# A change to a kernel

A Trainium2 kernel in Tile for eight cores. Each change is traced through the code before it is run; then its result is given, and at the end why.

## The inputs

From the reference program:

~~~python
kernel_name = 'mk_seq_postln_d1_jaxref_r8_1ed4a5'
~~~

The reference program's inputs, by name, type and shape, before any split over the cores:

~~~text
L0_attn_u: bfloat16 [32, 256, 128]
L0_attn_a_params: bfloat16 [64]
L0_attn_B_w: bfloat16 [128, 128]
L0_attn_C_w: bfloat16 [128, 128]
L0_attn_D: bfloat16 [128]
L0_ffn_router_w: bfloat16 [128, 8]
L0_ffn_router_b: bfloat16 [8]
L0_ffn_sw1: bfloat16 [128, 256]
L0_ffn_sb1: bfloat16 [256]
L0_ffn_sw2: bfloat16 [256, 128]
L0_ffn_sb2: bfloat16 [128]
L0_ffn_rw1: bfloat16 [8, 128, 256]
L0_ffn_rb1: bfloat16 [8, 256]
L0_ffn_rw2: bfloat16 [8, 256, 128]
L0_ffn_rb2: bfloat16 [8, 128]
~~~

## The kernel

This version passes the check below.

~~~python
import math
import ml_dtypes
import numpy as np
from concourse import bass, libnrt, mybir
BF = mybir.dt.bfloat16
F32 = mybir.dt.float32
ALU = mybir.AluOpType
ACTF = mybir.ActivationFunctionType
AX = mybir.AxisListType
ET = mybir.EngineType
NB = 4
S = 256
D = 128
H = 256
E = 8
NCH = 2
EPS = 1e-5
def input_shard_spec():
    return {"L0_attn_u": (("core_a", "core_b", "hbm"), None, None)}
def _hi_lo(x):
    hi = x.astype(ml_dtypes.bfloat16)
    lo = (x - hi.astype(np.float64)).astype(ml_dtypes.bfloat16)
    return hi, lo
def _constants():
    n = np.arange(128)
    k = np.arange(64)
    f = np.zeros((128, 128))
    f[:64] = np.sqrt(2 / 128) * np.cos(2 * np.pi * np.outer(k, n) / 128)
    f[64:] = -np.sqrt(2 / 128) * np.sin(2 * np.pi * np.outer(k, n) / 128)
    f[0] = np.sqrt(1 / 128)
    f[64] = np.sqrt(1 / 128) * (-1.0) ** n
    jf = np.concatenate([f[64:], -f[:64]], 0)
    ft = np.concatenate([f.T, jf.T], 1)
    fhi, flo = _hi_lo(ft)
    sine = np.zeros((128, 128))
    sine[:63] = -2 * np.sin(2 * np.pi * np.outer(np.arange(1, 64), np.arange(128) % 64) / 128)
    shi, slo = _hi_lo(sine)
    ident = np.eye(128).astype(ml_dtypes.bfloat16)
    cen = (np.eye(128) - 1 / 128).astype(ml_dtypes.bfloat16)
    first = np.concatenate([shi, slo, ident], 1)
    second = np.concatenate([fhi, flo, cen], 1)
    return np.ascontiguousarray(first), np.ascontiguousarray(second)
def kernel(tc, ins, outs):
    nc = tc.nc
    out = outs[0]
    g = lambda k: ins[k]
    c1_np, c2_np = _constants()
    c1_d = nc.inline_tensor(c1_np, name="const_first")
    c2_d = nc.inline_tensor(c2_np, name="const_second")
    with (
        tc.sbuf_pool(name="keep", bufs=1) as keep,
        tc.sbuf_pool(name="work", bufs=3) as work,
        tc.psum_pool(name="ps", bufs=8) as psp,
    ):
        every = [keep.tile([128, 8, 512], BF, name=f"every{c}") for c in range(NCH)]
        mine = [keep.tile([128, 4, 128], BF, name=f"mine{c}") for c in range(NCH)]
        with tc.collective(
            replica_groups=[list(range(8))],
            shared_outs=[t[:] for t in every],
            sems=NCH,
        ) as cc:
            _body(tc, nc, g, c1_d, c2_d, keep, work, psp, every, mine, cc, out)
def _ps(psp, shape, dt=F32):
    return psp.tile(shape, dt, tag="ps", name="ps")
def _body(tc, nc, g, c1_d, c2_d, keep, work, psp, every, mine, cc, out):
    mm = nc.tensor.matmul
    warm = keep.tile([128, 1], F32, name="warm")
    nc.vector.memset(warm[:], 0.0)
    a_sb = keep.tile([128, 1], BF, name="a_sb")
    nc.vector.memset(a_sb[:], 0.0)
    c1 = keep.tile([128, 384], BF, name="c1")
    nc.scalar.dma_start(out=c1[:], in_=c1_d[:, :])
    c2 = keep.tile([128, 640], BF, name="c2")
    nc.scalar.dma_start(out=c2[:], in_=c2_d[:, :])
    nc.scalar.activation(warm[:], warm[:], ACTF.Sin)
    nc.sync.dma_start(out=a_sb[0:64, :], in_=g("L0_attn_a_params").rearrange("(p o) -> p o", o=1))
    u = g("L0_attn_u")
    u_sb = [keep.tile([128, 2, 2, 128], BF, name=f"u{c}") for c in range(NCH)]
    for c in range(NCH):
        nc.sync.dma_start(
            out=u_sb[c][:],
            in_=u[2 * c : 2 * c + 2].rearrange("b (p j) d -> p b (j d)", j=2),
        )
    b_sb = keep.tile([128, 128], BF, name="b_sb")
    nc.gpsimd.dma_start(out=b_sb[:], in_=g("L0_attn_B_w")[:, :])
    cw_sb = keep.tile([128, 128], BF, name="cw_sb")
    nc.gpsimd.dma_start(out=cw_sb[:], in_=g("L0_attn_C_w")[:, :])
    d_sb = keep.tile([128, 1], BF, name="d_sb")
    nc.gpsimd.dma_start(out=d_sb[:], in_=g("L0_attn_D").rearrange("(p o) -> p o", o=1))
    tt = keep.tile([128, S], F32, name="tt")
    nc.gpsimd.iota(tt[:], pattern=[[1, S]], base=0, channel_multiplier=0, allow_small_or_imprecise_dtypes=True)
    nc.vector.tensor_scalar(tt[:], tt[:], -2.0 / math.pi, None, op0=ALU.mult)
    sw1 = keep.tile([128, H], BF, name="sw1")
    nc.sync.dma_start(out=sw1[:], in_=g("L0_ffn_sw1")[:, :])
    rw1 = keep.tile([128, E, H], BF, name="rw1")
    rw2 = keep.tile([128, E, 2, 128], BF, name="rw2")
    sw2 = keep.tile([128, 2, 128], BF, name="sw2")
    sb1 = keep.tile([128, 2], BF, name="sb1")
    rb1 = keep.tile([128, E, 2], BF, name="rb1")
    rw = keep.tile([128, E], BF, name="rw")
    rb = keep.tile([128, E], BF, name="rb")
    nc.sync.dma_start(out=sb1[:], in_=g("L0_ffn_sb1").rearrange("(p j) -> p j", j=2))
    nc.sync.dma_start(out=rb1[:], in_=g("L0_ffn_rb1").rearrange("e (p j) -> p e j", j=2))
    nc.gpsimd.dma_start(out=rw[:], in_=g("L0_ffn_router_w")[:, :])
    nc.gpsimd.dma_start(out=rb[:], in_=g("L0_ffn_router_b").rearrange("(o e) -> o e", o=1).broadcast_to([128, E]))
    for h in range(2):
        es = slice(4 * h, 4 * h + 4)
        nc.sync.dma_start(out=rw1[:, es], in_=g("L0_ffn_rw1")[es].rearrange("e d h -> d e h"))
    nc.sync.dma_start(out=sw2[:], in_=g("L0_ffn_sw2").rearrange("(p j) d -> p j d", j=2))
    for h in range(2):
        es = slice(4 * h, 4 * h + 4)
        nc.sync.dma_start(out=rw2[:, es], in_=g("L0_ffn_rw2")[es].rearrange("e (p j) d -> p e j d", j=2))
    rmat = keep.tile([128, 4, 128], BF, name="rmat")
    nc.gpsimd.memset(rmat[:], 0.0)
    for blk in range(4):
        nc.gpsimd.dma_start(out=rmat[32 * blk : 32 * blk + 8, blk, :], in_=g("L0_ffn_rb2")[:, :])
        nc.gpsimd.dma_start(
            out=rmat[32 * blk + 8 : 32 * blk + 9, blk, :],
            in_=g("L0_ffn_sb2").rearrange("(o d) -> o d", o=1),
        )
    wt = [keep.tile([128, 4, 32], BF, name=f"wt{c}") for c in range(NCH)]
    for c in range(NCH):
        nc.gpsimd.memset(wt[c][:], 0.0)
        nc.gpsimd.memset(wt[c][:, :, 8:9], 1.0)
    ones = keep.tile([128, 128], BF, name="ones")
    nc.gpsimd.memset(ones[:], 1.0 / 128)
    epsv = keep.tile([128, 1], F32, name="epsv")
    nc.gpsimd.memset(epsv[:], EPS)
    half = keep.tile([128, 8], F32, name="half")
    nc.gpsimd.memset(half[:, 0:4], 0.5)
    nc.gpsimd.memset(half[:, 4:8], -0.5)
    hpi = keep.tile([128, 1], F32, name="hpi")
    nc.gpsimd.memset(hpi[:], math.pi / 2)
    ident = c1[:, 256:384]
    cen = c2[:, 512:640]
    om_ps = _ps(psp, [128, 1])
    mm(om_ps[:], lhsT=c1[:, 0:128], rhs=a_sb[:], start=True, stop=False)
    mm(om_ps[:], lhsT=c1[:, 128:256], rhs=a_sb[:], start=False, stop=True)
    om = keep.tile([128, 1], F32, name="om")
    nc.vector.tensor_copy(om[:], om_ps[:])
    q = keep.tile([128, 1], F32, name="q")
    nc.vector.tensor_scalar(q[:], om[:], om[:], 1.0, op0=ALU.mult, op1=ALU.add)
    nc.gpsimd.tensor_tensor(q[:], q[:], half[:, 0:1], op=ALU.pow)
    nc.vector.tensor_scalar(q[:], q[:], 1.0, None, op0=ALU.add)
    nc.vector.reciprocal(q[:], q[:])
    x = keep.tile([128, 1], F32, name="x")
    nc.vector.tensor_tensor(x[:], om[:], q[:], op=ALU.mult)
    at = keep.tile([128, 1], F32, name="at")
    nc.scalar.activation(at[:], x[:], ACTF.Arctan)
    big = 1.5 * 2.0**23
    nt = keep.tile([128, S], F32, name="nt")
    nc.vector.tensor_scalar(nt[:], tt[:], at[:], big, op0=ALU.mult, op1=ALU.add)
    nc.vector.tensor_scalar(nt[:], nt[:], big, None, op0=ALU.subtract)
    ph = keep.tile([128, S], F32, name="ph")
    nc.vector.scalar_tensor_tensor(ph[:], tt[:], at[:], nt[:], op0=ALU.mult, op1=ALU.subtract)
    ph2 = keep.tile([128, S], F32, name="ph2")
    nc.vector.scalar_tensor_tensor(ph2[:], ph[:], -1.0, ph[:], op0=ALU.mult, op1=ALU.max)
    cs = keep.tile([128, 2, S], F32, name="cs")
    tp = 2 * math.pi * (1 - 2.0**-22)
    nc.scalar.activation(cs[:, 1], ph[:], ACTF.Sin, scale=tp)
    nc.scalar.activation(cs[:, 0], ph2[:], ACTF.Sin, scale=-tp, bias=hpi[:])
    nc.scalar.activation(warm[:], cs[:, 0, 0:1], ACTF.Square)
    nc.scalar.activation(warm[:], warm[:], ACTF.Abs_reciprocal_sqrt, bias=epsv[:])
    fb_ps = _ps(psp, [128, 256])
    mm(fb_ps[:], lhsT=b_sb[:], rhs=c2[:, 0:256], start=True, stop=False)
    mm(fb_ps[:], lhsT=b_sb[:], rhs=c2[:, 256:512], start=False, stop=True)
    fb = keep.tile([128, 256], BF, name="fb")
    nc.vector.tensor_copy(fb[:], fb_ps[:])
    uT = [keep.tile([128, S], BF, name=f"uT{b}") for b in range(NB)]
    def load_uT(b):
        t_ps = _ps(psp, [128, 2, 128], BF)
        for j in range(2):
            nc.tensor.transpose(t_ps[:, j], u_sb[b // 2][:, b % 2, j], ident)
        nc.scalar.copy(uT[b][:].rearrange("d (p j) -> d j p", j=2), t_ps[:])
    load_uT(0)
    load_uT(1)
    ct_ps = _ps(psp, [128, 128], BF)
    nc.tensor.transpose(ct_ps[:], cw_sb[:], ident)
    ct = keep.tile([128, 128], BF, name="ct")
    nc.scalar.copy(ct[:], ct_ps[:])
    m_ps = _ps(psp, [128, 2, 128])
    for i in range(2):
        mm(m_ps[:, i], lhsT=c2[:, 128 * i : 128 * i + 128], rhs=ct[:], start=i == 0, stop=False, skip_group_check=True)
        mm(m_ps[:, i], lhsT=c2[:, 256 + 128 * i : 384 + 128 * i], rhs=ct[:], start=False, stop=True, skip_group_check=True)
    msum = keep.tile([128, 2], F32, name="msum")
    nc.vector.tensor_reduce(msum[:], m_ps[:], axis=AX.X, op=ALU.add)
    nc.vector.tensor_scalar(msum[:], msum[:], 1.0 / 128, None, op0=ALU.mult)
    mt = keep.tile([128, 2, 128], BF, name="mt")
    for i in range(2):
        nc.vector.tensor_scalar(mt[:, i], m_ps[:, i], msum[:, i : i + 1], None, op0=ALU.subtract)
    d1 = keep.tile([128, 1], F32, name="d1")
    nc.vector.tensor_scalar(d1[:], d_sb[:], 1.0, None, op0=ALU.add)
    amat = keep.tile([128, 128], BF, name="amat")
    nc.vector.tensor_scalar(amat[:], cen, d1[:], None, op0=ALU.mult)
    x1T = [keep.tile([128, 2, 2, 128], BF, name=f"x1T{c}") for c in range(NCH)]
    def ssm(b):
        v_ps = _ps(psp, [128, 2, S])
        for i in range(2):
            mm(v_ps[:, i], lhsT=fb[:, 128 * i : 128 * i + 128], rhs=uT[b][:], start=i == 0, stop=True, skip_group_check=True)
        w = work.tile([128, 2, S], F32, name="w")
        nc.vector.tensor_tensor(w[:], v_ps[:], cs[:], op=ALU.mult)
        st = work.tile([128, S], F32, name="st")
        nc.vector.tensor_tensor_scan(st[:], w[:, 0], w[:, 1], 0.0, op0=ALU.add, op1=ALU.add)
        gt = work.tile([128, 2, S], BF, name="gt")
        eng = nc.vector if b < 2 else nc.gpsimd
        eng.tensor_tensor(gt[:], st[:].unsqueeze(1).broadcast_to([128, 2, S]), cs[:], op=ALU.mult)
        return gt
    def ln1_chunk0(b, gt):
        z_ps = _ps(psp, [128, S])
        mm(z_ps[:], lhsT=amat[:], rhs=uT[b][:], start=True, stop=False)
        mm(z_ps[:], lhsT=mt[:, 0], rhs=gt[:, 0], start=False, stop=False)
        mm(z_ps[:], lhsT=mt[:, 1], rhs=gt[:, 1], start=False, stop=True)
        sq = work.tile([128, S], BF, name="sq")
        nc.scalar.activation(sq[:], z_ps[:], ACTF.Square)
        var_ps = _ps(psp, [128, S])
        mm(var_ps[:], lhsT=ones[:], rhs=sq[:], start=True, stop=True)
        std = work.tile([128, S], F32, name="std")
        nc.scalar.activation(std[:], var_ps[:], ACTF.Abs_reciprocal_sqrt, bias=epsv[:])
        nc.vector.tensor_tensor(
            x1T[b // 2][:, b % 2],
            z_ps[:].rearrange("d (p j) -> d j p", j=2),
            std[:].rearrange("d (p j) -> d j p", j=2),
            op=ALU.mult,
        )
    def ln1_chunk1(gts):
        z_ps = _ps(psp, [128, 4, 128])
        for k in range(4):
            b, j = divmod(k, 2)
            tok = lambda ap: ap.rearrange("s (p j) -> s j p", j=2)[:, j]
            mm(z_ps[:, k], lhsT=tok(uT[2 + b][:]), rhs=amat[:], start=k == 0, stop=False, skip_group_check=True)
            mm(z_ps[:, k], lhsT=tok(gts[b][:, 0]), rhs=mt[:, 0], start=False, stop=False, skip_group_check=True)
            mm(z_ps[:, k], lhsT=tok(gts[b][:, 1]), rhs=mt[:, 1], start=False, stop=True, skip_group_check=True)
        x1 = work.tile([128, 4, 128], BF, name="x1")
        layernorm(z_ps, x1)
        t_ps = _ps(psp, [128, 4, 128], BF)
        for k in range(4):
            nc.tensor.transpose(t_ps[:, k], x1[:, k], ident)
        nc.vector.tensor_copy(x1T[1][:].rearrange("d b j p -> d (b j) p"), t_ps[:])
    def layernorm(z, o):
        st6 = work.tile([128, 4, 6], F32, name="st6")
        mv = work.tile([128, 4, 2], F32, name="mv")
        for k in range(4):
            nc.vector.bn_stats(st6[:, k], z[:, k])
        for k in range(4):
            nc.vector.bn_aggr(mv[:, k], st6[:, k])
        rs = work.tile([128, 4], F32, name="rs")
        nc.vector.tensor_scalar(rs[:], mv[:, :, 1], EPS, None, op0=ALU.add)
        nc.gpsimd.tensor_tensor(rs[:], rs[:], half[:, 4:8], op=ALU.pow)
        for k in range(4):
            nc.vector.tensor_scalar(
                o[:, k], z[:, k], mv[:, k, 0:1], rs[:, k : k + 1], op0=ALU.subtract, op1=ALU.mult
            )
    def route(c):
        x1f = x1T[c][:].rearrange("d b j p -> d (b j) p")
        lg_ps = _ps(psp, [128, 4, E])
        for k in range(4):
            mm(lg_ps[:, k], lhsT=x1f[:, k], rhs=rw[:], start=k == 0, stop=True, skip_group_check=True)
        lg = work.tile([128, 4, E], F32, name="lg")
        nc.vector.tensor_tensor(lg[:], lg_ps[:], rb[:].unsqueeze(1).broadcast_to([128, 4, E]), op=ALU.add)
        m8 = work.tile([128, 4, 8], F32, name="m8")
        for k in range(4):
            nc.vector.max(m8[:, k], lg[:, k])
        ex = work.tile([128, 4, E], F32, name="ex")
        nc.vector.tensor_tensor(ex[:], lg[:], m8[:, :, 0:1].broadcast_to([128, 4, E]), op=ALU.subtract)
        nc.scalar.activation(ex[:], ex[:], ACTF.Tanh, scale=0.5)
        den = work.tile([128, 4, E], F32, name="den")
        nc.vector.tensor_scalar(den[:], ex[:], -1.0, 1.0, op0=ALU.mult, op1=ALU.add)
        nc.vector.tensor_scalar(ex[:], ex[:], 1.0, None, op0=ALU.add)
        nc.vector.reciprocal(den[:], den[:])
        nc.vector.tensor_tensor(ex[:], ex[:], den[:], op=ALU.mult)
        zs = work.tile([128, 4], F32, name="zs")
        nc.vector.tensor_reduce(zs[:], ex[:], axis=AX.X, op=ALU.add)
        nc.vector.reciprocal(zs[:], zs[:])
        mk = work.tile([128, 4, E], F32, name="mk")
        nc.vector.tensor_tensor(mk[:], lg[:], m8[:, :, 1:2].broadcast_to([128, 4, E]), op=ALU.is_ge)
        nc.vector.tensor_tensor(mk[:], mk[:], ex[:], op=ALU.mult)
        nc.vector.tensor_tensor(wt[c][:, :, 0:8], mk[:], zs[:].unsqueeze(2).broadcast_to([128, 4, E]), op=ALU.mult)
        wT_ps = _ps(psp, [128, 128], BF)
        nc.tensor.transpose(wT_ps[:], wt[c][:].rearrange("p k e -> p (k e)"), ident)
        wT = work.tile([128, 128], BF, name="wT")
        nc.vector.tensor_copy(wT[:], wT_ps[:])
        return wT
    def ffn(c):
        wT = route(c)
        x1f = x1T[c][:].rearrange("d b j p -> d (b j) p")
        x1a = x1T[c][:].rearrange("d b j p -> d (b j p)")
        z2 = _ps(psp, [128, 4, 128])
        for k in range(4):
            mm(z2[:, k], lhsT=x1f[:, k], rhs=ident, start=k == 0, stop=False, skip_group_check=True)
        for e in [0, 1, 2, 3, 4, 5, 6, 7, 8]:
            w1 = rw1[:, e] if e < 8 else sw1[:]
            w1 = w1.rearrange("d (q j) -> d j q", j=2)
            b1 = rb1[:, e] if e < 8 else sb1[:]
            w2 = rw2[:, e] if e < 8 else sw2[:]
            h = work.tile([128, 2, 4, 128], BF, name="h")
            for j in range(2):
                h_ps = _ps(psp, [128, 512])
                mm(h_ps[:], lhsT=w1[:, j], rhs=x1a, start=True, stop=True)
                nc.scalar.activation(
                    h[:, j].rearrange("p k t -> p (k t)"), h_ps[:], ACTF.Gelu, bias=b1[:, j : j + 1]
                )
            if e == 8:
                for k in range(4):
                    for j in range(2):
                        mm(z2[:, k], lhsT=h[:, j, k], rhs=w2[:, j], start=False, stop=(j == 1), skip_group_check=True)
                continue
            eo = _ps(psp, [128, 4, 128])
            for k in range(4):
                for j in range(2):
                    mm(eo[:, k], lhsT=h[:, j, k], rhs=w2[:, j], start=(k == 0 and j == 0), stop=(j == 1), skip_group_check=True)
            xw = work.tile([128, 4, 128], BF, name="xw")
            nc.vector.tensor_tensor(xw[:], eo[:], wt[c][:, :, e : e + 1].broadcast_to([128, 4, 128]), op=ALU.mult)
            mm(z2[:].rearrange("p k d -> p (k d)"), lhsT=ident, rhs=xw[:].rearrange("p k d -> p (k d)"), start=False, stop=False, skip_group_check=True)
            if e == 0:
                mm(z2[:].rearrange("p k d -> p (k d)"), lhsT=wT[:], rhs=rmat[:].rearrange("p k d -> p (k d)"), start=False, stop=False, skip_group_check=True)
        layernorm(z2, mine[c])
    def finish(c):
        src = mine[c][:].rearrange("p k d -> p (k d)")
        o = out.rearrange("(r b) (p j) d -> p r b (j d)", r=8, j=2)
        for arm in tc.SwitchCoreId([ET.Pool, ET.SP], n=128):
            rank = arm.logical % 8
            base = arm.logical - rank
            phys0 = libnrt.logical_to_physical_core_id(base, arm.node_id_4)
            pa0 = libnrt.PhysicalAddress.from_phys(phys0, node_id=arm.node_id_4)
            if rank == 0:
                cc.wait_entry_barrier(synchronizes=[every[c][:]])
                total = sum(
                    bin(libnrt.get_dma_mask_from_physical(libnrt.logical_to_physical_core_id(base + r, arm.node_id_4), phys0)).count("1")
                    for r in range(1, 8)
                )
                nc.sync.dma_start(out=o[:, 0, 2 * c : 2 * c + 2], in_=src.rearrange("p (b x) -> p b x", b=2))
                cc.wait_inc(cc.sems[c], total, acquire=[every[c][:]])
                for r in range(1, 8):
                    nc.sync.dma_start(
                        out=o[:, r, 2 * c : 2 * c + 2],
                        in_=every[c][:, r].rearrange("p (b x) -> p b x", b=2),
                    )
            else:
                cc.remote_dma(
                    every[c][:, rank],
                    src,
                    remote_sem=cc.sems[c],
                    pid=pa0.pnc,
                    routing_id=pa0.rid,
                    dma_engine_mask=libnrt.get_dma_mask_from_physical(int(arm) % 128, phys0),
                )
    for b in range(2):
        ln1_chunk0(b, ssm(b))
    nc.scalar.activation(warm[:], x1T[0][:, 1, 1, 0:1], ACTF.Gelu)
    load_uT(2)
    load_uT(3)
    ffn(0)
    ln1_chunk1([ssm(2), ssm(3)])
    finish(0)
    ffn(1)
    finish(1)
~~~

## The check

Each version is built for the chip and then run in the instruction-level simulator with its race detector on. The run must end, and the outputs must be finite and agree with the reference within bounds. A version can fail by a data race, a semaphore race, a deadlock, NaN or inf, wrong values, a read of memory that it has not written, or a refusal by the build. The simulator fills memory that was never written with NaN and refuses most reads of bytes that still belong to an earlier tile. Tile gives a tile its slot at its first write; tiles of one tag take their slots in the order in which the code first writes them, while other ready work may be reordered; a deadlock over slots is found when the kernel is built. The race detector takes semaphore waits and drains, with what follows from them, as order. Queue order serves between TensorE's matmuls and transposes, except in the row-tile case below; on another engine it does not order a compute instruction's write after an earlier compute instruction's read, whatever the distance. It also counts as data races, when nothing orders them, two engines on one PSUM bank and 32-partition quadrant, reads included; two matmuls from different row tiles of one tiling mode into one bank and quadrant; and two Pool instructions in which different Q7 cores both read or both write the same 16 partitions, the cores being counted from each operand's start partition. A wait on an engine's compute instruction covers its earlier compute instructions. Most reads of SBUF or PSUM bytes last written under another tensor's name are refused, padding included.

## Change 1, to the kernel above

~~~diff
--- before.py
+++ after.py
@@ -13,7 +13,6 @@
 D = 128
 H = 256
 E = 8
-NCH = 2
 EPS = 1e-5
 def input_shard_spec():
     return {"L0_attn_u": (("core_a", "core_b", "hbm"), None, None)}
@@ -31,291 +30,342 @@
     f[64] = np.sqrt(1 / 128) * (-1.0) ** n
     jf = np.concatenate([f[64:], -f[:64]], 0)
     ft = np.concatenate([f.T, jf.T], 1)
-    fhi, flo = _hi_lo(ft)
     sine = np.zeros((128, 128))
     sine[:63] = -2 * np.sin(2 * np.pi * np.outer(np.arange(1, 64), np.arange(128) % 64) / 128)
     shi, slo = _hi_lo(sine)
     ident = np.eye(128).astype(ml_dtypes.bfloat16)
-    cen = (np.eye(128) - 1 / 128).astype(ml_dtypes.bfloat16)
+    v = -np.ones(128) / np.sqrt(128)
+    v[127] += 1
+    refl = np.eye(128) - 2 * np.outer(v, v) / (v @ v)
+    q = (np.eye(128) - 1 / 128) @ refl
+    q[:, 127] = 0
+    hz = refl.copy()
+    hz[:, 127] = 0
+    hhi, hlo = _hi_lo(hz)
     first = np.concatenate([shi, slo, ident], 1)
-    second = np.concatenate([fhi, flo, cen], 1)
-    return np.ascontiguousarray(first), np.ascontiguousarray(second)
+    second = np.concatenate([ft, q, np.eye(128)], 1).astype(np.float32)
+    third = np.concatenate([hhi, hlo, hz.T.astype(ml_dtypes.bfloat16)], 1)
+    return [np.ascontiguousarray(a) for a in (first, second, third)]
 def kernel(tc, ins, outs):
     nc = tc.nc
-    out = outs[0]
-    g = lambda k: ins[k]
-    c1_np, c2_np = _constants()
-    c1_d = nc.inline_tensor(c1_np, name="const_first")
-    c2_d = nc.inline_tensor(c2_np, name="const_second")
+    consts = [nc.inline_tensor(a, name=f"const{i}") for i, a in enumerate(_constants())]
     with (
         tc.sbuf_pool(name="keep", bufs=1) as keep,
         tc.sbuf_pool(name="work", bufs=3) as work,
-        tc.psum_pool(name="ps", bufs=8) as psp,
+        tc.sbuf_pool(name="hid", bufs=10) as hid,
+        tc.psum_pool(name="ph", bufs=2) as psh,
+        tc.psum_pool(name="pz", bufs=2) as psz,
+        tc.psum_pool(name="pm", bufs=2) as psm,
     ):
-        every = [keep.tile([128, 8, 512], BF, name=f"every{c}") for c in range(NCH)]
-        mine = [keep.tile([128, 4, 128], BF, name=f"mine{c}") for c in range(NCH)]
+        widths = [3, 1]
+        every = [keep.tile([128, 8, 256 * w], BF, name=f"every{c}") for c, w in enumerate(widths)]
+        mine = [keep.tile([128, w, 2, 128], BF, name=f"mine{c}") for c, w in enumerate(widths)]
         with tc.collective(
             replica_groups=[list(range(8))],
             shared_outs=[t[:] for t in every],
-            sems=NCH,
+            sems=2,
         ) as cc:
-            _body(tc, nc, g, c1_d, c2_d, keep, work, psp, every, mine, cc, out)
-def _ps(psp, shape, dt=F32):
-    return psp.tile(shape, dt, tag="ps", name="ps")
-def _body(tc, nc, g, c1_d, c2_d, keep, work, psp, every, mine, cc, out):
+            _body(tc, nc, ins, consts, keep, work, hid, psh, psz, psm, every, mine, cc, outs[0])
+def _body(tc, nc, ins, consts, keep, work, hid, psh, psz, psm, every, mine, cc, out):
+    g = lambda k: ins[k]
     mm = nc.tensor.matmul
-    warm = keep.tile([128, 1], F32, name="warm")
+    def gm(o, lhsT, rhs, start, stop=True):
+        mm(o, lhsT=lhsT, rhs=rhs, start=start, stop=stop, skip_group_check=True)
+    def pm(shape, dt=F32):
+        return psm.tile(shape, dt, tag="m", name="m")
+    def sb(shape, dt, name):
+        return keep.tile(shape, dt, name=name)
+    a_sb = sb([128, 1], BF, "a_sb")
+    nc.vector.memset(a_sb[:], 0.0)
+    warm = sb([128, 1], F32, "warm")
     nc.vector.memset(warm[:], 0.0)
-    a_sb = keep.tile([128, 1], BF, name="a_sb")
-    nc.vector.memset(a_sb[:], 0.0)
-    c1 = keep.tile([128, 384], BF, name="c1")
-    nc.scalar.dma_start(out=c1[:], in_=c1_d[:, :])
-    c2 = keep.tile([128, 640], BF, name="c2")
-    nc.scalar.dma_start(out=c2[:], in_=c2_d[:, :])
+    half = sb([128, 4], F32, "half")
+    nc.vector.memset(half[:, 0:2], 0.5)
+    nc.vector.memset(half[:, 2:4], -0.5)
+    epsv = sb([128, 1], F32, "epsv")
+    nc.vector.memset(epsv[:], EPS)
+    hpi = sb([128, 1], F32, "hpi")
+    nc.vector.memset(hpi[:], math.pi / 2)
+    ones = sb([128, 128], BF, "ones")
+    nc.vector.memset(ones[:], 1.0 / 128)
+    onesf = sb([128, 128], F32, "onesf")
+    nc.vector.memset(onesf[:], 1.0)
+    tt = sb([128, S], F32, "tt")
+    nc.gpsimd.iota(tt[:], pattern=[[1, S]], base=0, channel_multiplier=0, allow_small_or_imprecise_dtypes=True)
+    nc.vector.tensor_scalar(tt[:], tt[:], -2.0 / math.pi, None, op0=ALU.mult)
+    c1 = sb([128, 384], BF, "c1")
+    nc.scalar.dma_start(out=c1[:], in_=consts[0][:, :])
+    c2 = sb([128, 512], F32, "c2")
+    nc.scalar.dma_start(out=c2[:], in_=consts[1][:, :])
+    c3 = sb([128, 384], BF, "c3")
+    nc.scalar.dma_start(out=c3[:], in_=consts[2][:, :])
     nc.scalar.activation(warm[:], warm[:], ACTF.Sin)
     nc.sync.dma_start(out=a_sb[0:64, :], in_=g("L0_attn_a_params").rearrange("(p o) -> p o", o=1))
     u = g("L0_attn_u")
-    u_sb = [keep.tile([128, 2, 2, 128], BF, name=f"u{c}") for c in range(NCH)]
-    for c in range(NCH):
+    u_sb = [sb([128, 2, 2, 128], BF, f"u{c}") for c in range(2)]
+    def load_u(c):
         nc.sync.dma_start(
             out=u_sb[c][:],
             in_=u[2 * c : 2 * c + 2].rearrange("b (p j) d -> p b (j d)", j=2),
         )
-    b_sb = keep.tile([128, 128], BF, name="b_sb")
-    nc.gpsimd.dma_start(out=b_sb[:], in_=g("L0_attn_B_w")[:, :])
-    cw_sb = keep.tile([128, 128], BF, name="cw_sb")
+    load_u(0)
+    b_sb = sb([128, 128], BF, "b_sb")
+    nc.sync.dma_start(out=b_sb[:], in_=g("L0_attn_B_w")[:, :])
+    cw_sb = sb([128, 128], BF, "cw_sb")
     nc.gpsimd.dma_start(out=cw_sb[:], in_=g("L0_attn_C_w")[:, :])
-    d_sb = keep.tile([128, 1], BF, name="d_sb")
+    d_sb = sb([128, 1], BF, "d_sb")
     nc.gpsimd.dma_start(out=d_sb[:], in_=g("L0_attn_D").rearrange("(p o) -> p o", o=1))
-    tt = keep.tile([128, S], F32, name="tt")
-    nc.gpsimd.iota(tt[:], pattern=[[1, S]], base=0, channel_multiplier=0, allow_small_or_imprecise_dtypes=True)
-    nc.vector.tensor_scalar(tt[:], tt[:], -2.0 / math.pi, None, op0=ALU.mult)
-    sw1 = keep.tile([128, H], BF, name="sw1")
-    nc.sync.dma_start(out=sw1[:], in_=g("L0_ffn_sw1")[:, :])
-    rw1 = keep.tile([128, E, H], BF, name="rw1")
-    rw2 = keep.tile([128, E, 2, 128], BF, name="rw2")
-    sw2 = keep.tile([128, 2, 128], BF, name="sw2")
-    sb1 = keep.tile([128, 2], BF, name="sb1")
-    rb1 = keep.tile([128, E, 2], BF, name="rb1")
-    rw = keep.tile([128, E], BF, name="rw")
-    rb = keep.tile([128, E], BF, name="rb")
-    nc.sync.dma_start(out=sb1[:], in_=g("L0_ffn_sb1").rearrange("(p j) -> p j", j=2))
-    nc.sync.dma_start(out=rb1[:], in_=g("L0_ffn_rb1").rearrange("e (p j) -> p e j", j=2))
-    nc.gpsimd.dma_start(out=rw[:], in_=g("L0_ffn_router_w")[:, :])
-    nc.gpsimd.dma_start(out=rb[:], in_=g("L0_ffn_router_b").rearrange("(o e) -> o e", o=1).broadcast_to([128, E]))
+    wraw = sb([128, 9, H], BF, "wraw")
+    rwraw = sb([128, E], BF, "rwraw")
+    w1t = sb([128, 9, H], BF, "w1t")
+    rwt = sb([128, 2, E], BF, "rwt")
+    nc.sync.dma_start(out=wraw[:, 0:4], in_=g("L0_ffn_rw1")[0:4].rearrange("e d h -> d e h"))
+    nc.sync.dma_start(out=rwraw[:], in_=g("L0_ffn_router_w")[:, :])
+    nc.sync.dma_start(out=wraw[:, 4:8], in_=g("L0_ffn_rw1")[4:8].rearrange("e d h -> d e h"))
+    nc.sync.dma_start(out=wraw[:, 8], in_=g("L0_ffn_sw1")[:, :])
+    nc.vector.memset(rwt[:], 0.0)
+    nc.sync.dma_start(out=w1t[127:128, 0:8], in_=g("L0_ffn_rb1").rearrange("(o e) h -> o e h", o=1))
+    nc.sync.dma_start(out=rwt[127:128, 0], in_=g("L0_ffn_router_b").rearrange("(o h) -> o h", o=1))
+    nc.sync.dma_start(out=w1t[127:128, 8], in_=g("L0_ffn_sb1").rearrange("(o h) -> o h", o=1))
+    load_u(1)
+    w2 = sb([128, 9, 2, 128], BF, "w2")
     for h in range(2):
         es = slice(4 * h, 4 * h + 4)
-        nc.sync.dma_start(out=rw1[:, es], in_=g("L0_ffn_rw1")[es].rearrange("e d h -> d e h"))
-    nc.sync.dma_start(out=sw2[:], in_=g("L0_ffn_sw2").rearrange("(p j) d -> p j d", j=2))
-    for h in range(2):
-        es = slice(4 * h, 4 * h + 4)
-        nc.sync.dma_start(out=rw2[:, es], in_=g("L0_ffn_rw2")[es].rearrange("e (p j) d -> p e j d", j=2))
-    rmat = keep.tile([128, 4, 128], BF, name="rmat")
+        nc.sync.dma_start(out=w2[:, es], in_=g("L0_ffn_rw2")[es].rearrange("e (p j) d -> p e j d", j=2))
+    nc.sync.dma_start(out=w2[:, 8], in_=g("L0_ffn_sw2").rearrange("(p j) d -> p j d", j=2))
+    rmat = sb([128, 128], BF, "rmat")
     nc.gpsimd.memset(rmat[:], 0.0)
-    for blk in range(4):
-        nc.gpsimd.dma_start(out=rmat[32 * blk : 32 * blk + 8, blk, :], in_=g("L0_ffn_rb2")[:, :])
-        nc.gpsimd.dma_start(
-            out=rmat[32 * blk + 8 : 32 * blk + 9, blk, :],
-            in_=g("L0_ffn_sb2").rearrange("(o d) -> o d", o=1),
-        )
-    wt = [keep.tile([128, 4, 32], BF, name=f"wt{c}") for c in range(NCH)]
-    for c in range(NCH):
-        nc.gpsimd.memset(wt[c][:], 0.0)
-        nc.gpsimd.memset(wt[c][:, :, 8:9], 1.0)
-    ones = keep.tile([128, 128], BF, name="ones")
-    nc.gpsimd.memset(ones[:], 1.0 / 128)
-    epsv = keep.tile([128, 1], F32, name="epsv")
-    nc.gpsimd.memset(epsv[:], EPS)
-    half = keep.tile([128, 8], F32, name="half")
-    nc.gpsimd.memset(half[:, 0:4], 0.5)
-    nc.gpsimd.memset(half[:, 4:8], -0.5)
-    hpi = keep.tile([128, 1], F32, name="hpi")
-    nc.gpsimd.memset(hpi[:], math.pi / 2)
+    nc.sync.dma_start(out=rmat[0:8, :], in_=g("L0_ffn_rb2")[:, :])
+    nc.sync.dma_start(out=rmat[8:9, :], in_=g("L0_ffn_sb2").rearrange("(o h) -> o h", o=1))
+    x1T = [sb([128, 2, 128], BF, f"x1T{b}") for b in range(NB)]
+    wt = [sb([128, 2, 128], BF, f"wt{b}") for b in range(NB)]
     ident = c1[:, 256:384]
-    cen = c2[:, 512:640]
-    om_ps = _ps(psp, [128, 1])
-    mm(om_ps[:], lhsT=c1[:, 0:128], rhs=a_sb[:], start=True, stop=False)
-    mm(om_ps[:], lhsT=c1[:, 128:256], rhs=a_sb[:], start=False, stop=True)
-    om = keep.tile([128, 1], F32, name="om")
+    fT, qf, identf = c2[:, 0:256], c2[:, 256:384], c2[:, 384:512]
+    hhi, hlo, hr = c3[:, 0:128], c3[:, 128:256], c3[:, 256:384]
+    om_ps = pm([128, 1])
+    gm(om_ps[:], c1[:, 0:128], a_sb[:], True, False)
+    gm(om_ps[:], c1[:, 128:256], a_sb[:], False)
+    om = sb([128, 1], F32, "om")
     nc.vector.tensor_copy(om[:], om_ps[:])
-    q = keep.tile([128, 1], F32, name="q")
+    q = sb([128, 1], F32, "q")
     nc.vector.tensor_scalar(q[:], om[:], om[:], 1.0, op0=ALU.mult, op1=ALU.add)
     nc.gpsimd.tensor_tensor(q[:], q[:], half[:, 0:1], op=ALU.pow)
     nc.vector.tensor_scalar(q[:], q[:], 1.0, None, op0=ALU.add)
     nc.vector.reciprocal(q[:], q[:])
-    x = keep.tile([128, 1], F32, name="x")
+    x = sb([128, 1], F32, "x")
     nc.vector.tensor_tensor(x[:], om[:], q[:], op=ALU.mult)
-    at = keep.tile([128, 1], F32, name="at")
+    at = sb([128, 1], F32, "at")
     nc.scalar.activation(at[:], x[:], ACTF.Arctan)
     big = 1.5 * 2.0**23
-    nt = keep.tile([128, S], F32, name="nt")
+    nt = sb([128, S], F32, "nt")
     nc.vector.tensor_scalar(nt[:], tt[:], at[:], big, op0=ALU.mult, op1=ALU.add)
     nc.vector.tensor_scalar(nt[:], nt[:], big, None, op0=ALU.subtract)
-    ph = keep.tile([128, S], F32, name="ph")
+    ph = sb([128, S], F32, "ph")
     nc.vector.scalar_tensor_tensor(ph[:], tt[:], at[:], nt[:], op0=ALU.mult, op1=ALU.subtract)
-    ph2 = keep.tile([128, S], F32, name="ph2")
+    ph2 = sb([128, S], F32, "ph2")
     nc.vector.scalar_tensor_tensor(ph2[:], ph[:], -1.0, ph[:], op0=ALU.mult, op1=ALU.max)
-    cs = keep.tile([128, 2, S], F32, name="cs")
+    cs = sb([128, 2, S], F32, "cs")
     tp = 2 * math.pi * (1 - 2.0**-22)
     nc.scalar.activation(cs[:, 1], ph[:], ACTF.Sin, scale=tp)
     nc.scalar.activation(cs[:, 0], ph2[:], ACTF.Sin, scale=-tp, bias=hpi[:])
-    nc.scalar.activation(warm[:], cs[:, 0, 0:1], ACTF.Square)
-    nc.scalar.activation(warm[:], warm[:], ACTF.Abs_reciprocal_sqrt, bias=epsv[:])
-    fb_ps = _ps(psp, [128, 256])
-    mm(fb_ps[:], lhsT=b_sb[:], rhs=c2[:, 0:256], start=True, stop=False)
-    mm(fb_ps[:], lhsT=b_sb[:], rhs=c2[:, 256:512], start=False, stop=True)
-    fb = keep.tile([128, 256], BF, name="fb")
-    nc.vector.tensor_copy(fb[:], fb_ps[:])
-    uT = [keep.tile([128, S], BF, name=f"uT{b}") for b in range(NB)]
+    nc.scalar.activation(warm[:], cs[:, 0, 0:1], ACTF.Abs_reciprocal_sqrt, bias=epsv[:])
+    uT = [sb([128, S], BF, f"uT{b}") for b in range(NB)]
     def load_uT(b):
-        t_ps = _ps(psp, [128, 2, 128], BF)
+        t_ps = pm([128, 2, 128], BF)
         for j in range(2):
             nc.tensor.transpose(t_ps[:, j], u_sb[b // 2][:, b % 2, j], ident)
         nc.scalar.copy(uT[b][:].rearrange("d (p j) -> d j p", j=2), t_ps[:])
     load_uT(0)
+    bf = sb([128, 128], F32, "bf")
+    nc.vector.tensor_copy(bf[:], b_sb[:])
+    cf = sb([128, 128], F32, "cf")
+    nc.vector.tensor_copy(cf[:], cw_sb[:])
+    fb_ps = pm([128, 256])
+    gm(fb_ps[:], bf[:], fT, True)
+    fb = sb([128, 256], BF, "fb")
+    nc.scalar.copy(fb[:], fb_ps[:])
+    ct_ps = pm([128, 128])
+    gm(ct_ps[:], cf[:], qf, True)
+    ct = sb([128, 128], F32, "ct")
+    nc.scalar.copy(ct[:], ct_ps[:])
+    m_ps = pm([128, 2, 128])
+    for i in range(2):
+        gm(m_ps[:, i], fT[:, 128 * i : 128 * i + 128], ct[:], i == 0)
+    mt = sb([128, 2, 128], BF, "mt")
+    nc.scalar.copy(mt[:], m_ps[:])
+    d1 = sb([128, 1], F32, "d1")
+    nc.vector.tensor_scalar(d1[:], d_sb[:], 1.0, None, op0=ALU.add)
+    amat = sb([128, 128], BF, "amat")
+    nc.vector.tensor_scalar(amat[:], qf, d1[:], None, op0=ALU.mult)
     load_uT(1)
-    ct_ps = _ps(psp, [128, 128], BF)
-    nc.tensor.transpose(ct_ps[:], cw_sb[:], ident)
-    ct = keep.tile([128, 128], BF, name="ct")
-    nc.scalar.copy(ct[:], ct_ps[:])
-    m_ps = _ps(psp, [128, 2, 128])
-    for i in range(2):
-        mm(m_ps[:, i], lhsT=c2[:, 128 * i : 128 * i + 128], rhs=ct[:], start=i == 0, stop=False, skip_group_check=True)
-        mm(m_ps[:, i], lhsT=c2[:, 256 + 128 * i : 384 + 128 * i], rhs=ct[:], start=False, stop=True, skip_group_check=True)
-    msum = keep.tile([128, 2], F32, name="msum")
-    nc.vector.tensor_reduce(msum[:], m_ps[:], axis=AX.X, op=ALU.add)
-    nc.vector.tensor_scalar(msum[:], msum[:], 1.0 / 128, None, op0=ALU.mult)
-    mt = keep.tile([128, 2, 128], BF, name="mt")
-    for i in range(2):
-        nc.vector.tensor_scalar(mt[:, i], m_ps[:, i], msum[:, i : i + 1], None, op0=ALU.subtract)
-    d1 = keep.tile([128, 1], F32, name="d1")
-    nc.vector.tensor_scalar(d1[:], d_sb[:], 1.0, None, op0=ALU.add)
-    amat = keep.tile([128, 128], BF, name="amat")
-    nc.vector.tensor_scalar(amat[:], cen, d1[:], None, op0=ALU.mult)
-    x1T = [keep.tile([128, 2, 2, 128], BF, name=f"x1T{c}") for c in range(NCH)]
+    for b in range(NB):
+        nc.gpsimd.memset(x1T[b][:], 1.0)
+        nc.gpsimd.memset(wt[b][:], 0.0)
+        nc.gpsimd.memset(wt[b][:, :, 8:9], 1.0)
+    def rotate(lo, hi, eng):
+        p = psh.tile([128, 4, H], F32, tag="h", name="h")
+        for e in range(lo, hi, 2):
+            n = min(2, hi - e)
+            for t, w in enumerate((hhi, hlo)):
+                gm(p[:, e - lo : e - lo + n], w, wraw[:, e : e + n], t == 0, t == 1)
+        for e in range(lo, hi, 2):
+            n = min(2, hi - e)
+            eng[(e - lo) // 2](w1t[0:127, e : e + n], p[0:127, e - lo : e - lo + n])
+    def rotate_router():
+        p = pm([128, E])
+        gm(p[:], hhi, rwraw[:], True, False)
+        gm(p[:], hlo, rwraw[:], False)
+        nc.vector.tensor_copy(rwt[0:127, 0], p[0:127])
+        nc.vector.tensor_tensor(rwt[0:127, 1], p[0:127], rwt[0:127, 0], op=ALU.subtract)
     def ssm(b):
-        v_ps = _ps(psp, [128, 2, S])
+        v_ps = pm([128, 2, S])
         for i in range(2):
-            mm(v_ps[:, i], lhsT=fb[:, 128 * i : 128 * i + 128], rhs=uT[b][:], start=i == 0, stop=True, skip_group_check=True)
+            gm(v_ps[:, i], fb[:, 128 * i : 128 * i + 128], uT[b][:], i == 0)
         w = work.tile([128, 2, S], F32, name="w")
         nc.vector.tensor_tensor(w[:], v_ps[:], cs[:], op=ALU.mult)
         st = work.tile([128, S], F32, name="st")
         nc.vector.tensor_tensor_scan(st[:], w[:, 0], w[:, 1], 0.0, op0=ALU.add, op1=ALU.add)
         gt = work.tile([128, 2, S], BF, name="gt")
-        eng = nc.vector if b < 2 else nc.gpsimd
-        eng.tensor_tensor(gt[:], st[:].unsqueeze(1).broadcast_to([128, 2, S]), cs[:], op=ALU.mult)
+        if b == 0:
+            nc.gpsimd.tensor_tensor(gt[:, 1], st[:], cs[:, 1], op=ALU.mult)
+            nc.vector.tensor_tensor(gt[:, 0], st[:], cs[:, 0], op=ALU.mult)
+        else:
+            nc.gpsimd.tensor_tensor(gt[:], st[:].unsqueeze(1).broadcast_to([128, 2, S]), cs[:], op=ALU.mult)
         return gt
-    def ln1_chunk0(b, gt):
-        z_ps = _ps(psp, [128, S])
-        mm(z_ps[:], lhsT=amat[:], rhs=uT[b][:], start=True, stop=False)
-        mm(z_ps[:], lhsT=mt[:, 0], rhs=gt[:, 0], start=False, stop=False)
-        mm(z_ps[:], lhsT=mt[:, 1], rhs=gt[:, 1], start=False, stop=True)
-        sq = work.tile([128, S], BF, name="sq")
-        nc.scalar.activation(sq[:], z_ps[:], ACTF.Square)
-        var_ps = _ps(psp, [128, S])
-        mm(var_ps[:], lhsT=ones[:], rhs=sq[:], start=True, stop=True)
-        std = work.tile([128, S], F32, name="std")
-        nc.scalar.activation(std[:], var_ps[:], ACTF.Abs_reciprocal_sqrt, bias=epsv[:])
-        nc.vector.tensor_tensor(
-            x1T[b // 2][:, b % 2],
-            z_ps[:].rearrange("d (p j) -> d j p", j=2),
-            std[:].rearrange("d (p j) -> d j p", j=2),
-            op=ALU.mult,
-        )
-    def ln1_chunk1(gts):
-        z_ps = _ps(psp, [128, 4, 128])
-        for k in range(4):
-            b, j = divmod(k, 2)
-            tok = lambda ap: ap.rearrange("s (p j) -> s j p", j=2)[:, j]
-            mm(z_ps[:, k], lhsT=tok(uT[2 + b][:]), rhs=amat[:], start=k == 0, stop=False, skip_group_check=True)
-            mm(z_ps[:, k], lhsT=tok(gts[b][:, 0]), rhs=mt[:, 0], start=False, stop=False, skip_group_check=True)
-            mm(z_ps[:, k], lhsT=tok(gts[b][:, 1]), rhs=mt[:, 1], start=False, stop=True, skip_group_check=True)
-        x1 = work.tile([128, 4, 128], BF, name="x1")
-        layernorm(z_ps, x1)
-        t_ps = _ps(psp, [128, 4, 128], BF)
-        for k in range(4):
-            nc.tensor.transpose(t_ps[:, k], x1[:, k], ident)
-        nc.vector.tensor_copy(x1T[1][:].rearrange("d b j p -> d (b j) p"), t_ps[:])
-    def layernorm(z, o):
-        st6 = work.tile([128, 4, 6], F32, name="st6")
-        mv = work.tile([128, 4, 2], F32, name="mv")
-        for k in range(4):
-            nc.vector.bn_stats(st6[:, k], z[:, k])
-        for k in range(4):
-            nc.vector.bn_aggr(mv[:, k], st6[:, k])
-        rs = work.tile([128, 4], F32, name="rs")
-        nc.vector.tensor_scalar(rs[:], mv[:, :, 1], EPS, None, op0=ALU.add)
-        nc.gpsimd.tensor_tensor(rs[:], rs[:], half[:, 4:8], op=ALU.pow)
-        for k in range(4):
-            nc.vector.tensor_scalar(
-                o[:, k], z[:, k], mv[:, k, 0:1], rs[:, k : k + 1], op0=ALU.subtract, op1=ALU.mult
+    def ln1(b, gt):
+        zp = pm([128, 2, S])
+        z, bc = zp[:, 0], zp[:, 1]
+        gm(z, amat[:], uT[b][:], True, False)
+        gm(z, mt[:, 0], gt[:, 0], False, False)
+        gm(z, mt[:, 1], gt[:, 1], False)
+        zj = z.rearrange("d (p j) -> d j p", j=2)
+        sq = work.tile([128, 2, 128], BF, name="sq")
+        if b == 0:
+            zs = zj
+            nc.scalar.activation(sq[:], zj, ACTF.Square)
+            gm(bc, ones[:], sq[:].rearrange("d j p -> d (j p)"), False)
+            std = work.tile([128, 2, 128], F32, name="std")
+            nc.scalar.activation(std[:], bc.rearrange("d (j p) -> d j p", j=2), ACTF.Abs_reciprocal_sqrt, bias=epsv[:])
+            nc.scalar.activation(warm[:], std[:, 0, 0:1], ACTF.Gelu)
+            sc = std[0:127]
+        else:
+            zt = work.tile([128, 2, 128], F32, name="zt")
+            nc.scalar.copy(zt[:], zj)
+            nc.gpsimd.tensor_tensor(sq[:], zt[:], zt[:], op=ALU.mult)
+            zs = zt[:]
+            for j in range(2):
+                gm(bc[:, j : j + 1], sq[:, j], ones[:, 0:1], False)
+            rs = work.tile([128, 2], F32, name="rs")
+            nc.vector.tensor_scalar(rs[:], bc[:, 0:2], EPS, None, op0=ALU.add)
+            nc.gpsimd.tensor_tensor(rs[:], rs[:], half[:, 2:4], op=ALU.pow)
+            dg = work.tile([128, 2, 128], F32, name="dg")
+            nc.gpsimd.tensor_tensor(
+                dg[:],
+                identf.unsqueeze(1).broadcast_to([128, 2, 128]),
+                rs[:].unsqueeze(2).broadcast_to([128, 2, 128]),
+                op=ALU.mult,
             )
-    def route(c):
-        x1f = x1T[c][:].rearrange("d b j p -> d (b j) p")
-        lg_ps = _ps(psp, [128, 4, E])
-        for k in range(4):
-            mm(lg_ps[:, k], lhsT=x1f[:, k], rhs=rw[:], start=k == 0, stop=True, skip_group_check=True)
-        lg = work.tile([128, 4, E], F32, name="lg")
-        nc.vector.tensor_tensor(lg[:], lg_ps[:], rb[:].unsqueeze(1).broadcast_to([128, 4, E]), op=ALU.add)
-        m8 = work.tile([128, 4, 8], F32, name="m8")
-        for k in range(4):
+            gm(bc, onesf[:], dg[:].rearrange("p j t -> p (j t)"), True)
+            sc = bc[0:127].rearrange("d (j p) -> d j p", j=2)
+        nc.vector.tensor_tensor(x1T[b][0:127], zs[0:127], sc, op=ALU.mult)
+    def route(b):
+        lg = pm([128, 2, E])
+        for k in range(2):
+            for t in range(2):
+                gm(lg[:, k], x1T[b][:, k], rwt[:, t], k == 0 and t == 0, t == 1)
+        m8 = work.tile([128, 2, 8], F32, name="m8")
+        for k in range(2):
             nc.vector.max(m8[:, k], lg[:, k])
-        ex = work.tile([128, 4, E], F32, name="ex")
-        nc.vector.tensor_tensor(ex[:], lg[:], m8[:, :, 0:1].broadcast_to([128, 4, E]), op=ALU.subtract)
+        ex = work.tile([128, 2, E], F32, name="ex")
+        nc.vector.tensor_tensor(ex[:], lg[:], m8[:, :, 0:1].broadcast_to([128, 2, E]), op=ALU.subtract)
         nc.scalar.activation(ex[:], ex[:], ACTF.Tanh, scale=0.5)
-        den = work.tile([128, 4, E], F32, name="den")
+        mk = work.tile([128, 2, E], F32, name="mk")
+        nc.vector.tensor_tensor(mk[:], lg[:], m8[:, :, 1:2].broadcast_to([128, 2, E]), op=ALU.is_ge)
+        den = work.tile([128, 2, E], F32, name="den")
         nc.vector.tensor_scalar(den[:], ex[:], -1.0, 1.0, op0=ALU.mult, op1=ALU.add)
-        nc.vector.tensor_scalar(ex[:], ex[:], 1.0, None, op0=ALU.add)
         nc.vector.reciprocal(den[:], den[:])
-        nc.vector.tensor_tensor(ex[:], ex[:], den[:], op=ALU.mult)
-        zs = work.tile([128, 4], F32, name="zs")
+        nc.vector.scalar_tensor_tensor(ex[:], ex[:], 1.0, den[:], op0=ALU.add, op1=ALU.mult)
+        zs = work.tile([128, 2], F32, name="zs")
         nc.vector.tensor_reduce(zs[:], ex[:], axis=AX.X, op=ALU.add)
         nc.vector.reciprocal(zs[:], zs[:])
-        mk = work.tile([128, 4, E], F32, name="mk")
-        nc.vector.tensor_tensor(mk[:], lg[:], m8[:, :, 1:2].broadcast_to([128, 4, E]), op=ALU.is_ge)
         nc.vector.tensor_tensor(mk[:], mk[:], ex[:], op=ALU.mult)
-        nc.vector.tensor_tensor(wt[c][:, :, 0:8], mk[:], zs[:].unsqueeze(2).broadcast_to([128, 4, E]), op=ALU.mult)
-        wT_ps = _ps(psp, [128, 128], BF)
-        nc.tensor.transpose(wT_ps[:], wt[c][:].rearrange("p k e -> p (k e)"), ident)
-        wT = work.tile([128, 128], BF, name="wT")
+        nc.vector.tensor_tensor(wt[b][:, :, 0:8], mk[:], zs[:].unsqueeze(2).broadcast_to([128, 2, E]), op=ALU.mult)
+        wT_ps = pm([128, 2, 128], BF)
+        for k in range(2):
+            nc.tensor.transpose(wT_ps[:, k], wt[b][:, k], ident)
+        wT = work.tile([128, 2, 128], BF, name="wT")
         nc.vector.tensor_copy(wT[:], wT_ps[:])
-        return wT
-    def ffn(c):
-        wT = route(c)
-        x1f = x1T[c][:].rearrange("d b j p -> d (b j) p")
-        x1a = x1T[c][:].rearrange("d b j p -> d (b j p)")
-        z2 = _ps(psp, [128, 4, 128])
-        for k in range(4):
-            mm(z2[:, k], lhsT=x1f[:, k], rhs=ident, start=k == 0, stop=False, skip_group_check=True)
-        for e in [0, 1, 2, 3, 4, 5, 6, 7, 8]:
-            w1 = rw1[:, e] if e < 8 else sw1[:]
-            w1 = w1.rearrange("d (q j) -> d j q", j=2)
-            b1 = rb1[:, e] if e < 8 else sb1[:]
-            w2 = rw2[:, e] if e < 8 else sw2[:]
-            h = work.tile([128, 2, 4, 128], BF, name="h")
-            for j in range(2):
-                h_ps = _ps(psp, [128, 512])
-                mm(h_ps[:], lhsT=w1[:, j], rhs=x1a, start=True, stop=True)
-                nc.scalar.activation(
-                    h[:, j].rearrange("p k t -> p (k t)"), h_ps[:], ACTF.Gelu, bias=b1[:, j : j + 1]
+        wd = nc.dram_tensor(f"wd{b}", [8, 256], BF)
+        nc.sync.dma_start(out=wd[:, :], in_=wT[0:8].rearrange("e k t -> e (k t)"))
+        wb = work.tile([128, 8, 256], BF, name="wb")
+        nc.sync.dma_start(out=wb[:], in_=wd[:, :].unsqueeze(0).broadcast_to([128, 8, 256]))
+        return wT, wb
+    pairs = [(0, 2), (2, 4), (4, 6), (6, 8), (8, 9)]
+    def l1(b):
+        xa = x1T[b][:].rearrange("d j p -> d (j p)")
+        hs = []
+        for lo, hi in pairs:
+            p = psh.tile([128, 4, 256], F32, tag="h", name="h")
+            for e in range(lo, hi):
+                we = w1t[:, e].rearrange("d (q j) -> d j q", j=2)
+                for j in range(2):
+                    gm(p[:, 2 * (e - lo) + j], we[:, j], xa, j == 0)
+            n = 2 * (hi - lo)
+            h = hid.tile([128, n, 256], BF, name=f"h{n}")
+            nc.scalar.activation(h[:].rearrange("p a t -> p (a t)"), p[:, 0:n].rearrange("p a t -> p (a t)"), ACTF.Gelu)
+            hs.append(h)
+        return hs
+    def l2(b, hs, rt):
+        wT, wb = rt
+        z2 = psz.tile([128, 2, 128], F32, tag="z", name="z")
+        for k in range(2):
+            gm(z2[:, k], x1T[b][:, k], hr, k == 0, False)
+            gm(z2[:, k], wT[:, k], rmat[:], False, False)
+        for (lo, hi), h in zip(pairs, hs):
+            n = hi - lo
+            if n == 2:
+                hw = hid.tile([128, 4, 256], BF, name="hw")
+                eng = nc.gpsimd if lo == 0 else nc.vector
+                eng.tensor_tensor(
+                    hw[:].rearrange("p (e j) t -> p e j t", j=2),
+                    h[:].rearrange("p (e j) t -> p e j t", j=2),
+                    wb[:, lo:hi].unsqueeze(2).broadcast_to([128, 2, 2, 256]),
+                    op=ALU.mult,
                 )
-            if e == 8:
-                for k in range(4):
-                    for j in range(2):
-                        mm(z2[:, k], lhsT=h[:, j, k], rhs=w2[:, j], start=False, stop=(j == 1), skip_group_check=True)
-                continue
-            eo = _ps(psp, [128, 4, 128])
-            for k in range(4):
+                h = hw
+            for e in range(lo, hi):
                 for j in range(2):
-                    mm(eo[:, k], lhsT=h[:, j, k], rhs=w2[:, j], start=(k == 0 and j == 0), stop=(j == 1), skip_group_check=True)
-            xw = work.tile([128, 4, 128], BF, name="xw")
-            nc.vector.tensor_tensor(xw[:], eo[:], wt[c][:, :, e : e + 1].broadcast_to([128, 4, 128]), op=ALU.mult)
-            mm(z2[:].rearrange("p k d -> p (k d)"), lhsT=ident, rhs=xw[:].rearrange("p k d -> p (k d)"), start=False, stop=False, skip_group_check=True)
-            if e == 0:
-                mm(z2[:].rearrange("p k d -> p (k d)"), lhsT=wT[:], rhs=rmat[:].rearrange("p k d -> p (k d)"), start=False, stop=False, skip_group_check=True)
-        layernorm(z2, mine[c])
+                    for k in range(2):
+                        gm(
+                            z2[:, k],
+                            h[:, 2 * (e - lo) + j, 128 * k : 128 * k + 128],
+                            w2[:, e, j],
+                            False,
+                            e == 8 and j == 1,
+                        )
+        return z2
+    def ln2(b, z2):
+        o = mine[b // 3][:, b % 3]
+        st6 = work.tile([128, 2, 6], F32, name="st6")
+        mv = work.tile([128, 2, 2], F32, name="mv")
+        for k in range(2):
+            nc.vector.bn_stats(st6[:, k], z2[:, k])
+        for k in range(2):
+            nc.vector.bn_aggr(mv[:, k], st6[:, k])
+        rs = work.tile([128, 2], F32, name="rs2")
+        if b == NB - 1:
+            nc.scalar.activation(rs[:], mv[:, :, 1], ACTF.Abs_reciprocal_sqrt, bias=epsv[:])
+        else:
+            nc.vector.tensor_scalar(rs[:], mv[:, :, 1], EPS, None, op0=ALU.add)
+            nc.gpsimd.tensor_tensor(rs[:], rs[:], half[:, 2:4], op=ALU.pow)
+        for k in range(2):
+            nc.vector.tensor_scalar(
+                o[:, k], z2[:, k], mv[:, k, 0:1], rs[:, k : k + 1], op0=ALU.subtract, op1=ALU.mult
+            )
     def finish(c):
-        src = mine[c][:].rearrange("p k d -> p (k d)")
+        w = mine[c].shape[1]
+        b0 = 3 * c
+        src = mine[c][:].rearrange("p b k d -> p (b k d)")
         o = out.rearrange("(r b) (p j) d -> p r b (j d)", r=8, j=2)
         for arm in tc.SwitchCoreId([ET.Pool, ET.SP], n=128):
             rank = arm.logical % 8
@@ -328,12 +378,12 @@
                     bin(libnrt.get_dma_mask_from_physical(libnrt.logical_to_physical_core_id(base + r, arm.node_id_4), phys0)).count("1")
                     for r in range(1, 8)
                 )
-                nc.sync.dma_start(out=o[:, 0, 2 * c : 2 * c + 2], in_=src.rearrange("p (b x) -> p b x", b=2))
+                nc.sync.dma_start(out=o[:, 0, b0 : b0 + w], in_=src.rearrange("p (b x) -> p b x", b=w))
                 cc.wait_inc(cc.sems[c], total, acquire=[every[c][:]])
-                for r in range(1, 8):
+                for b in range(w):
                     nc.sync.dma_start(
-                        out=o[:, r, 2 * c : 2 * c + 2],
-                        in_=every[c][:, r].rearrange("p (b x) -> p b x", b=2),
+                        out=o[:, 1:8, b0 + b],
+                        in_=every[c][:, 1:8].rearrange("p r (b x) -> p r b x", b=w)[:, :, b],
                     )
             else:
                 cc.remote_dma(
@@ -344,13 +394,31 @@
                     routing_id=pa0.rid,
                     dma_engine_mask=libnrt.get_dma_mask_from_physical(int(arm) % 128, phys0),
                 )
-    for b in range(2):
-        ln1_chunk0(b, ssm(b))
-    nc.scalar.activation(warm[:], x1T[0][:, 1, 1, 0:1], ACTF.Gelu)
-    load_uT(2)
-    load_uT(3)
-    ffn(0)
-    ln1_chunk1([ssm(2), ssm(3)])
+    av, vv = nc.scalar.copy, nc.vector.tensor_copy
+    gt = ssm(0)
+    ln1(0, gt)
+    rotate(0, 4, [av, av])
+    gt = ssm(1)
+    rotate_router()
+    rotate(4, 8, [av, vv])
+    rotate(8, 9, [av])
+    hs, rt, z2 = [None] * NB, [None] * NB, [None] * NB
+    for b in range(NB):
+        hs[b] = l1(b)
+        if b == 0:
+            load_uT(2)
+            load_uT(3)
+        rt[b] = route(b)
+        if b + 1 < NB:
+            ln1(b + 1, gt)
+        if b + 2 < NB:
+            gt = ssm(b + 2)
+        if b == NB - 1:
+            nc.scalar.activation(warm[:], hs[b][-1][:, 0, 0:1], ACTF.Abs_reciprocal_sqrt, bias=epsv[:])
+        if b > 0:
+            z2[b - 1] = l2(b - 1, hs[b - 1], rt[b - 1])
+            ln2(b - 1, z2[b - 1])
     finish(0)
-    ffn(1)
+    z2[3] = l2(3, hs[3], rt[3])
+    ln2(3, z2[3])
     finish(1)
~~~

### Trace

1. Hunks in order.
- `NCH` goes. `_constants` returns three arrays: `first` (bf16), `second` (fp32 `[ft, q, I]`), `third` (`hhi, hlo, hz.T`).
- Pools: `hid` bufs=10; PSUM `ph`, `pz`, `pm` with bufs=2 each. `every`/`mine` are sized by `widths = [3, 1]`.
- Setup: vector memsets, fp32 `c2`, `wraw`, `w1t` and `rwt` with bias rows at partition 127, `w2`, and one `rmat`.
- `fb`, `ct`, `mt`, `amat` come from fp32 matmuls. `rotate`/`rotate_router` fill `w1t`/`rwt`.
- `ssm`, `ln1`, `route`, `l1`, `l2`, `ln2` work per batch. `route` goes through DRAM `wd{b}`.
- `finish` sends widths 3 and 1 and stores seven ranks per DMA. The final loop is pipelined.

2. Constants. `v = -1/sqrt(128) + e127`, so `refl` swaps e127 with the unit mean direction and is symmetric. Column 127 of `(I - 1/128) @ refl` is therefore zero, so `q[:, 127] = 0` discards only rounding. The other 127 components keep the centred vector's norm. `z` becomes the rotated centred activation, and the variance from `ones` = 1/128 is unchanged. Weights need `refl @ w`: `gm(p, hhi, wraw)` plus `hlo` gives hz.T w, whose rows 0..126 are that product. The algebra holds.

3. Does the new `ct` match the old transpose? Old: `ct = cw.T`, `m = ft.T @ ct`, then centred along d. New: `gm(ct_ps, cf, qf)` gives cw.T q, then `fT.T @ ct`, centred and rotated. `amat` is `qf * d1` by row, and as lhsT it gives q.T diag(1+D) u. Both agree. Each fp32 matmul has fp32 on both sides (`bf`/`fT`, `cf`/`qf`, `fT`/`ct`, `onesf`/`dg`), and all write fp32 PSUM.

4. PSUM space. `ph` tiles `[128,4,256]` fp32 take 4096 bytes, two banks, times 2 = 4. `pz` takes 2 and `pm` takes 2. The sum is 8 banks exactly.

5. Accumulation bits. `l1`: each `p[:, 2*(e-lo)+j]` is 1 KiB, so expert lo fills bank 0 and lo+1 bank 1. `start = j == 0` clears each bank once; j=1 finds clear bits and overwrites, as the Trainium skill's PSUM page describes for disjoint columns. `rotate` writes 512 columns, one bank, per start. `z2`: only k=0's first matmul starts; k=1's first overwrites, and later ones add. `route`: start only at k=0,t=0; k=0,t=1 adds, k=1,t=0 overwrites.

6. `ln1`: `zp` is one bank, z in columns 0..255 and bc in 256..511. Only z's first matmul starts, so b=0's `gm(bc, ones, ..., False)` overwrites. For b>0, columns 256 and 257 receive the variances by token. Then `gm(bc, onesf, dg, True)` clears the bank's bits: is z still needed? `nc.scalar.copy(zt[:], zj)` took it earlier and `zs = zt[:]`. The full 256 bc columns are overwritten with `rs[t,j]` on every partition. `rs` was read from bc before `dg` existed, which orders that start. The final vector multiply has one PSUM input in both branches.

7. Partition 127. `x1T[b]` is memset to 1.0, then only `x1T[b][0:127]` is replaced, so row 127 stays 1. `w1t[127:128, 0:8]`, `w1t[127:128, 8]` and `rwt[127:128, 0]` hold the biases; `rwt[:,1]` row 127 stays 0 from the memset. `rotate(0,4)`, `(4,8)`, `(8,9)` fill rows 0..126 of all nine slots before `l1(0)`. In `l2`, `hr` row 127 is zero, so the ones row adds nothing and the residual is the centred x1. No byte of the matmul operands is unwritten.

8. `route`. `wt` is memset to 0 with column 8 at 1; columns 0..7 are written. Transposes give `wT` rows 0..7 weights, row 8 ones, rest zero. `rmat` rows 0..7 are rb2, row 8 sb2, rest zero, so `wT.T @ rmat` is the second-layer bias. `wd` is `[8, 256]` indexed by k*128+t, the same token order as `xa` ("d (j p)").

9. Question: is the read of `wd` into `wb` ordered after the write? Both are sync DMAs, and the Trainium skill's DMA page says that two DMAs on one queue are not ordered without the completion semaphore. The code writes no wait. `wd` comes from `nc.dram_tensor`, not a pool, so order depends on the dependency tracker seeing DRAM accesses of one named tensor. The framework takes over all semaphores, and both instructions name the same handle, each `wd{b}` used once. How the tracker treats a non-pool DRAM tensor is not printed. This remains the residual risk, not a finding.

10. `l2` multiply. `wb[:, lo:hi].unsqueeze(2).broadcast_to([128,2,2,256])` has three free dims, (256,2), (0,2), (1,256); the Vector pages give tensor_tensor three 3-D patterns, partitions being counted separately. All operands are SBUF, so the Pool case at `lo == 0` is legal. Second-layer weights use hidden index q*2+j on both sides. Expert 8 stays unscaled, as before.

11. Slots. `pm` bufs=2: every tile's last reader precedes or is independent of the next tile's writer in code order (v_ps, zp, lg, wT_ps in turn). `h4` uses 4 per batch: b=0 and b=1 hold 8; l1(2) takes two more and then needs `l2(0)`, issued earlier. `h2` has its own slots: 1 per batch against 10. `wT`/`wb` have two live against 3. `z2` has 2. No cycle appears.

12. Pool cores. All Pool operands start at partition 0 (`x1T`, `wt`, `rmat`, `zt`, `dg`, `hw`, gt), so core k always meets its own 16 partitions. Partition 127 is reached only by DMA. No Pool operand is PSUM.

13. PSUM sharing. In `rotate(4, 8, [av, vv])` ACT reads bank 0 and DVE bank 1 of one tile. The Gelu over `p[:, 0:n]` reads up to two banks, which the advanced page allows. Same-bank pairs of two engines inside a tile are serialised.

14. `finish`. `mine[0]` is `[128,3,2,128]`, filled by ln2(0..2) before `finish(0)`; `mine[1]` by ln2(3). `src` is 768 or 256 wide and `every[c][:, rank]` matches. The store `o[:, 1:8, b0+b]` is `[128,7,256]` on both sides. One remote DMA per rank per c leaves `total` right. Core 0 waits on SP, but ranks 1..7 wait for nothing that follows it. `wb` for batch 3 is issued before `finish(0)`.

15. Precision. Rotated weights round once to bf16; router weights keep hi and lo. The new `rwt` subtraction has one PSUM input. Residual rounding is of the size the bf16 x1 had before.

16. Weighing. No certain fault was found. The riskiest access is the read of `wd[:, :]` into `wb`, closed only if the framework draws the edge from `out=wd[:, :]`; a missing edge would be a DRAM race. The partition-127 read is closed by `nc.gpsimd.memset(x1T[b][:], 1.0)`. The forecast is a pass.

Verdict before the run: it passes the check (chance of passing: 76 in 100).

### Result

The version passed the check.

## Why change 1 passed

A near version was refused by the build:

~~~text
AssertionError: tensor_tensor: in0 and in1 cannot both be in PSUM; an instruction reads at most one non-scalar input from PSUM (copy one to SBUF first)
~~~

From that version to this one:

~~~diff
--- before.py
+++ after.py
@@ -241,6 +241,7 @@
         zj = z.rearrange("d (p j) -> d j p", j=2)
         sq = work.tile([128, 2, 128], BF, name="sq")
-        nc.scalar.activation(sq[:], zj, ACTF.Square)
         if b == 0:
+            zs = zj
+            nc.scalar.activation(sq[:], zj, ACTF.Square)
             gm(bc, ones[:], sq[:].rearrange("d j p -> d (j p)"), False)
             std = work.tile([128, 2, 128], F32, name="std")
@@ -249,4 +250,8 @@
             sc = std[0:127]
         else:
+            zt = work.tile([128, 2, 128], F32, name="zt")
+            nc.scalar.copy(zt[:], zj)
+            nc.gpsimd.tensor_tensor(sq[:], zt[:], zt[:], op=ALU.mult)
+            zs = zt[:]
             for j in range(2):
                 gm(bc[:, j : j + 1], sq[:, j], ones[:, 0:1], False)
@@ -263,5 +268,5 @@
             gm(bc, onesf[:], dg[:].rearrange("p j t -> p (j t)"), True)
             sc = bc[0:127].rearrange("d (j p) -> d j p", j=2)
-        nc.vector.tensor_tensor(x1T[b][0:127], zj[0:127], sc, op=ALU.mult)
+        nc.vector.tensor_tensor(x1T[b][0:127], zs[0:127], sc, op=ALU.mult)
     def route(b):
         lg = pm([128, 2, E])
~~~

The riskiest line is `nc.vector.tensor_tensor(x1T[b][0:127], zs[0:127], sc, op=ALU.mult)`. For `b > 0`, `sc` is `bc[0:127]`, half of the PSUM tile `zp`; `z` is the other half. The near version passed `zj[0:127]` as in0, so both inputs lay in PSUM, and the build refused exactly that: "in0 and in1 cannot both be in PSUM". The message names no tile; among the differing lines, the `b > 0` call is the pair that fits.

Here `nc.scalar.copy(zt[:], zj)` puts z in SBUF and `zs = zt[:]` makes it in0, leaving `sc` as the only PSUM input. For `b == 0`, `zs = zj` stays in PSUM, but `sc = std[0:127]` is SBUF. For `b > 0` the square also moves to `nc.gpsimd.tensor_tensor(sq[:], zt[:], zt[:], op=ALU.mult)`, legal because `zt` is SBUF and Pool cannot read PSUM.

The rule comes from the message and also from the Trainium skill's PSUM page, which says that a VectorE instruction given two PSUM tensor inputs reads the second as zeros with no error. The refused version was not run on a chip.

In the kernel before the change, `ln1_chunk0` multiplied `z_ps` by `std`, an SBUF tile, which kept the rule.

The trace in hindsight. Step 6 decided it: it took z through `zs = zt[:]` and counted "one PSUM input in both branches", which recounts correctly as `zj` with `std`, and `zt` with `bc`. Step 12 is false in "Partition 127 is reached only by DMA": `nc.gpsimd.memset(x1T[b][:], 1.0)` and the `wt` memsets write all 128 partitions, 127 included. Step 1 is false for `amat`, which comes from a `nc.vector.tensor_scalar` of `qf` by `d1` and from no matmul, as step 3 has it. Step 5's 512 columns per start do not hold for `rotate(8, 9, [av])`, which writes 256; the bank is still cleared only once there. Step 9's doubt about the write and read of `wd{b}` rested on the unseen dependency tracker; the pass settles it for the simulator only.

To carry over. When a rewrite leaves a broadcast factor in PSUM instead of copying it to SBUF, check for every branch that the other tensor input of the Vector instruction that uses it is in SBUF.
